# A change to a kernel

A Trainium2 kernel in Tile. Each change is traced through the code before it is run; then its result is given, and at the end why.

## The inputs

From the reference program:

~~~python
kernel_name = 'mk_decoder_postln_d1_seqx_r4_27f9b8'
~~~

The reference program's inputs, by name, type and shape:

~~~text
x: float32 [2, 1024, 256]
ctx_1024: float32 [2, 77, 256]
L0_attn_Wq: float32 [256, 1024]
L0_attn_Wk: float32 [256, 1024]
L0_attn_Wv: float32 [256, 1024]
L0_attn_Wo: float32 [1024, 256]
L0_attn_bo: float32 [256]
L0_xattn_w_q: float32 [256, 1024]
L0_xattn_w_k: float32 [256, 1024]
L0_xattn_w_v: float32 [256, 1024]
L0_xattn_w_o: float32 [1024, 256]
L0_ffn_w_r: float32 [256, 1]
L0_ffn_b_r: float32 [1]
L0_ffn_W1: float32 [256, 1024]
L0_ffn_b1: float32 [1024]
L0_ffn_W2: float32 [1024, 256]
L0_ffn_b2: float32 [256]
~~~

## The kernel

This version passes the check below. Parts that the changes do not touch are left out, as marked.

~~~python
from contextlib import ExitStack
import concourse.bass as bass
import concourse.tile as tile
from concourse import mybir
from concourse._compat import with_exitstack
from concourse.masks import make_causal_mask, make_identity, make_upper_triangular
F32 = mybir.dt.float32
U32 = mybir.dt.uint32
AF = mybir.ActivationFunctionType
ALU = mybir.AluOpType
AX = mybir.AxisListType
PSUM = bass.MemoryType.PSUM
DRAM = bass.MemoryType.DRAM
P, R32 = 128, 32
B, T, C = 2, 1024, 256
H, D = 16, 64
INNER = H * D
S = 77
FF = 1024
NT = T // P
NC = C // P
NP = INNER // P
NF = FF // P
NB = 512
KEEP = T // 2
SCALE = D**-0.5
EPS = 1e-5
MASKED = -1e30
# ... lines 29 to 52 left out
):
    nc = tc.nc
    V, A, G, TE = nc.vector, nc.scalar, nc.gpsimd, nc.tensor
    const = ctx.enter_context(tc.tile_pool(name="const", bufs=1))
    xpool = ctx.enter_context(tc.tile_pool(name="x", bufs=2))
    work = ctx.enter_context(tc.tile_pool(name="work", bufs=2))
    small = ctx.enter_context(tc.tile_pool(name="small", bufs=4))
    dram = ctx.enter_context(tc.tile_pool(name="dram", bufs=2, space=DRAM))
    turn = [0]
    def evacuate(dst, src):
        turn[0] ^= 1
        if turn[0]:
            V.tensor_copy(dst, src)
        else:
            A.copy(dst, src)
    ident = const.tile([P, P], F32)
    make_identity(nc, ident)
    causal = const.tile([P, P], F32)
    make_causal_mask(nc, causal, MASKED)
    neg_half = const.tile([P, 1], F32)
    G.memset(neg_half, -0.5)
    ones = const.tile([P, P], F32)
    G.memset(ones, 1.0)
    earlier = const.tile([P, P], F32)
    make_upper_triangular(nc, earlier, diag=False)
    place = const.tile([P, NT], F32)
    G.iota(place, [[P, NT]], 0, 1, allow_small_or_imprecise_dtypes=True)
    def load_wide(w, tag):
        t = wpool.tile([P, NC, INNER], F32, tag=tag, name=f"w_{tag}")
        nc.sync.dma_start(t, w.rearrange("(c p) n -> p c n", p=P))
        return t
    def load_tall(w):
        t = wpool.tile([P, NP, C], F32, tag="tall", name="w_tall", bufs=2)
        nc.sync.dma_start(t, w.rearrange("(c p) n -> p c n", p=P))
        return t
    def load_x(b):
        t = xpool.tile([P, NT, C + 1], F32, tag="x", name=f"x_{b}")
        nc.sync.dma_start(t[:, :, :C], x[b].rearrange("(t p) c -> p t c", p=P))
        G.iota(t[:, :, C], [[P, NT]], b * T, 1, allow_small_or_imprecise_dtypes=True)
        return t
    def transposed_tile(dst, src, i, pool):
        pt = pool.tile([P, NC, P], F32, tag="t", name="pt_x")
        for c in range(NC):
            TE.transpose(pt[:, c, :], src[:, i, c * P : (c + 1) * P], ident)
        evacuate(dst[:, :, i * P : (i + 1) * P], pt)
    def layernorm(dst, y):
        st = small.tile([P, 6], F32, tag="st", name="st")
        V.bn_stats(st, y)
        mv = small.tile([P, 2], F32, tag="mv", name="mv", bufs=8)
        V.bn_aggr(mv, st)
        ve = small.tile([P, 1], F32, tag="ve", name="ve", bufs=8)
        V.tensor_scalar(ve, mv[:, 1:2], EPS, None, ALU.add)
        rs = small.tile([P, 1], F32, tag="rs", name="rs", bufs=8)
        G.tensor_tensor(rs, ve, neg_half, ALU.pow)
        return lambda: V.tensor_scalar(dst, y, mv[:, 0:1], rs, ALU.subtract, ALU.mult)
    def project_tile(attn_t, cols, w, pool, tag):
        po = pool.tile([P, C], F32, tag=tag, name="po_proj")
        for c in range(NP):
            TE.matmul(po, attn_t[:, c, cols], w[:, c, :], start=(c == 0), stop=(c == NP - 1))
        return po
    bo = const.tile([P, C], F32)
    b2 = const.tile([P, C], F32)
    b_r = const.tile([P, 1], F32)
    b1 = const.tile([P, NF], F32)
    w_r = const.tile([P, C], F32)
    cx = const.tile([S, B, C], F32)
# ... lines 119 to 121 left out
    with (
        tc.tile_pool(name="early1", bufs=1) as e1,
        tc.tile_pool(name="early2", bufs=2) as e2,
        tc.tile_pool(name="self2", bufs=2) as s2,
        tc.tile_pool(name="self1", bufs=1) as s1,
        tc.tile_pool(name="ps_s", bufs=2, space=PSUM) as ps_s,
        tc.tile_pool(name="ring", bufs=4, space=PSUM) as ring,
    ):
        cos = e1.tile([P, T], F32, name="cos")
        sin = e1.tile([P, T], F32, name="sin")
        fence = s1.tile([P, T], F32, name="fence")
        G.memset(fence[:, : T - P], 0.0)
        G.tensor_copy(fence[:, T - P :], causal)
        wo = s1.tile([P, NP, C], F32, name="wo")
        p_t = s1.tile([P, (NT + 1) * NT, P], F32, name="pT")
        attn_d = [dram.tile([NP, P, T], F32, tag="attn", name="attn_d") for _ in range(B)]
        x_ts = {}
        xs = [xpool.tile([P, NT, C + 1], F32, tag="x", name="x_0")]
        def load(t, src):
            return lambda: nc.sync.dma_start(t, src)
        later = {
# ... lines 143 to 151 left out
        def turn_x(b, first, last):
            if b not in x_ts:
                x_ts[b] = e1.tile([P, NC, T], F32, tag="xT", name=f"xT_{b}")
            for i in range(first, last):
                transposed_tile(x_ts[b], xs[b], i, ring)
        swapped = lambda t: t.rearrange("(h two) i n -> h two (i n)", two=2)
        class Pair:
            def __init__(self, n):
                self.n, (self.b, self.hp) = n, keys[n]
                self.pp, self.raw, self.turned, self.p, self.spans = {}, {}, {}, {}, {}
                self.w = self.kq = self.v = self.out = None
            def weights(self):
                if self.w is not None:
                    return
                self.w = e2.tile([P, NC, 3, P], F32, tag="w", name="w_pair")
                cols = slice(self.hp * P, (self.hp + 1) * P)
                for i, w in enumerate((L0_attn_Wk, L0_attn_Wq, L0_attn_Wv)):
                    nc.sync.dma_start(self.w[:, :, i, :], w.rearrange("(c p) n -> p c n", p=P)[:, :, cols])
            def project(self, of, n):
                if self.kq is None:
                    self.kq = s2.tile([P, 2, T], F32, tag="kq", name="kq")
                toks = slice(n * NB, (n + 1) * NB)
                pp = self.pp[of, n] = ring.tile([P, NB], F32, tag="t", name="pp_kq")
                for c in range(NC):
                    TE.matmul(
                        pp, self.w[:, c, "kq".index(of), :], x_ts[self.b][:, c, toks],
                        start=(c == 0), stop=(c == NC - 1),
                    )
            def evacuated(self, of, n):
                if n not in self.raw:
                    self.raw[n] = e2.tile([P, 2, NB], F32, tag="raw", name="raw")
                A.copy(self.raw[n][:, "kq".index(of), :], self.pp[of, n])
            def swap(self, n):
                self.turned[n] = e2.tile([P, 2, NB], F32, tag="turned", name="turned")
                src, dst = swapped(self.raw[n]), swapped(self.turned[n])
                for i in range(2):
                    nc.sync.dma_start(dst[:, i, :], src[:, 1 - i, :])
            def twice(self, table, n):
                return table[:, n * NB : (n + 1) * NB].unsqueeze(1).to_broadcast([P, 2, NB])
            def cosine(self, n, E=G):
                E.tensor_tensor(self.kq[:, :, n * NB : (n + 1) * NB], self.raw[n], self.twice(cos, n), ALU.mult)
            def sine(self, n, E=G):
                E.tensor_tensor(self.turned[n], self.turned[n], self.twice(sin, n), ALU.mult)
            def rotated(self, n, E=G):
                dst = self.kq[:, :, n * NB : (n + 1) * NB]
                E.tensor_tensor(dst, dst, self.turned[n], ALU.add)
            def values(self, n):
                pv = self.pp["v", n] = ring.tile([P, NT // 2, P], F32, tag="t", name="pp_v")
                for i in range(NT // 2):
                    toks = slice((n + i) * P, (n + i + 1) * P)
                    for c in range(NC):
                        TE.matmul(
                            pv[:, i, :], x_ts[self.b][:, c, toks], self.w[:, c, 2, :],
                            start=(c == 0), stop=(c == NC - 1),
                        )
            def kept(self, n):
                if self.v is None:
                    self.v = e1.tile([P, NT, P], F32, tag="v", name="v")
                    self.v_d = dram.tile([R32, K4, P], F32, tag="v", name="v_d")
                A.copy(self.v[:, n : n + NT // 2, :], self.pp["v", n])
            def spread(self):
                for r in range(4):
                    nc.sync.dma_start(
                        self.v_d.rearrange("k (n r) d -> r k n d", r=4)[r], self.v[r * R32 : (r + 1) * R32, :, :]
                    )
            def copies(self):
                self.v4 = s1.tile([P, K4, P], F32, tag="v4", name="v4")
                for r in range(4):
                    nc.scalar.dma_start(self.v4[r * R32 : (r + 1) * R32, :, :], self.v_d)
            def scores(self, g):
                if g == 0:
                    self.sums = small.tile([P, 2, NT], F32, tag="sums", name="sums")
                spans, at = [], 0
                self.ps = [ps_s.tile([P, T], F32, tag="s", name="ps_scores") for _ in range(2)]
                for t in groups[g]:
                    end = at + (t + 1) * P
                    spans.append((t, slice(at, end)))
                    m = at
                    while m < end:
                        e = min(m - m % NB + NB, end)
                        for j in range(2):
                            rows = slice(j * D, (j + 1) * D)
                            TE.matmul(
                                self.ps[j][:, m:e], self.kq[rows, 1, t * P : (t + 1) * P],
                                self.kq[rows, 0, m - at : e - at], start=True, stop=True,
                            )
                        m = e
                    at = end
                self.spans[g] = spans
            def least(self, g, j):
                p = self.p[g, j] = s2.tile([P, T], F32, tag="p", name="p", bufs=5)
                neg = self.p[g, j, 0] = small.tile([P, len(groups[g])], F32, tag="neg", name="neg", bufs=6)
                for i, (t, span) in enumerate(self.spans[g]):
                    V.tensor_tensor_reduce(
                        p[:, span], self.ps[j][:, span], fence[:, T - (t + 1) * P :],
                        -SCALE, -MASKED, ALU.add, ALU.min, neg[:, i : i + 1],
                    )
            def exponentials(self, g, j):
                p, neg = self.p[g, j], self.p[g, j, 0]
                for i, (t, span) in enumerate(self.spans[g]):
                    A.activation(
                        p[:, span], p[:, span], AF.Exp, bias=neg[:, i : i + 1], scale=-1.0,
                        accum_out=self.sums[:, j, t : t + 1],
                    )
            def turn(self, g, j):
                for t, span in self.spans[g]:
                    first = (t, NT * (t + 1))[j]
                    step = (NT, 1)[j]
                    V.transpose(
                        p_t[:, first : first + t * step + 1 : step, :],
                        self.p[g, j][:, span].rearrange("p (n k) -> p n k", k=P),
                    )
            def sums_row(self):
                self.pr = ring.tile([2 * NT, P], F32, tag="t", name="pr_sums")
                TE.transpose(self.pr, self.sums.rearrange("p j t -> p (j t)"), ident)
            def inverse(self):
                self.inv = small.tile([2 * NT, P], F32, tag="inv", name="inv", bufs=2)
                V.reciprocal(self.inv, self.pr)
            def flat(self):
                self.inv_d = dram.tile([2, NT * P], F32, tag="inv", name="inv_d")
                nc.sync.dma_start(self.inv_d.rearrange("j (t q) -> (j t) q", q=P), self.inv)
            def along(self):
                self.over = s1.tile([P, NT, P], F32, tag="over", name="over")
                for j in range(2):
                    nc.sync.dma_start(
                        self.over[j * D : (j + 1) * D, :, :].rearrange("p t q -> p (t q)"),
                        self.inv_d[j, :].partition_broadcast(D),
                    )
            def output(self, n):
                if n == 0:
                    self.po = [ring.tile([P, NT, R32], F32, tag="t", name="po_self") for _ in range(4)]
# ... lines 283 to 295 left out
            def gathered(self, r):
                if self.out is None:
                    self.out = s2.tile([P, NT, P], F32, tag="out", name="out_pair")
                A.copy(self.out[:, :, r * R32 : (r + 1) * R32], self.po[r])
            def gathered_scaled(self, r):
                if self.out is None:
                    self.out = s2.tile([P, NT, P], F32, tag="out", name="out_pair")
                span = slice(r * R32, (r + 1) * R32)
                V.tensor_tensor(self.out[:, :, span], self.po[r], self.over[:, :, span], ALU.mult)
            def scaled(self):
                G.tensor_tensor(self.out, self.out, self.over, ALU.mult)
            def store(self):
                nc.sync.dma_start(
                    attn_d[self.b][self.hp], self.out.rearrange("p t q -> p (t q)")
                )
        class Closing:
            def __init__(self, b, i):
                self.b, self.i, self.y = b, i, None
            def load(self):
                i = self.i
                if self.b == 0:
                    self.n, at = NP, s2.tile([P, NP, P], F32, tag="at", name="attnT")
                else:
                    self.n, tag = NP - 1, ("raw", "turned", "raw", "turned", "at", "at")[i % 6]
                    at = (s2 if tag == "at" else e2).tile(
                        [P, NP, P] if tag == "at" else [P, 2, NB], F32, tag=tag, name="attnT"
                    )
                    if tag != "at":
                        at = at.rearrange("p i (c t) -> p (i c) t", t=P)
                self.at = at
                nc.sync.dma_start(
                    at[:, : self.n, :],
                    attn_d[self.b].rearrange("c p t -> p c t")[:, : self.n, i * P : (i + 1) * P],
                )
            def project(self):
                self.xb = work.tile([P, C], F32, tag="xb", name="xb", bufs=6)
                G.tensor_tensor(self.xb, xs[self.b][:, self.i, :C], bo, ALU.add)
                if (self.b, self.i) == (0, NT - 1):
                    self.po = ps_s.tile([P, T], F32, tag="s", name="po_proj")[:, :C]
                else:
                    self.po = ring.tile([P, C], F32, tag="t", name="po_proj")
                for c in range(NP):
                    of = self.at[:, c, :] if c < self.n else pairs[-1].out[:, self.i, :]
                    TE.matmul(self.po, of, wo[:, c, :], start=(c == 0), stop=(c == NP - 1))
            def keep(self):
                self.y = work.tile([P, C], F32, tag="y", name="y", bufs=6)
                A.copy(self.y, self.po)
                self.po = self.y
            def norm(self):
                if self.y is None:
                    self.y = work.tile([P, C], F32, tag="y", name="y", bufs=6)
                V.tensor_tensor(self.y, self.po, self.xb, ALU.add)
                self.finish = layernorm(xs[self.b][:, self.i, :C], self.y)
# ... lines 349 to 395 left out
        ending = """
# ... lines 397 to 399 left out
            15R00 15X11 15S2 14V6 14V7 15X10 15T20 15T21 14O0 15R01 15S3 14O3 5C 15R10 15l 15X21 13M 15T30 15X20
            15T31 15R11 15R21 15X30 15R20 15X31 15R30 14O1 13W 15S4 14Q 15T41 15T40 5U 15R31 14I 14O2 15X41
            15X40 6A 6C 15R40 15R41 15Q 15I 5Y 6U 15V0 14D 4Z 14B 6Y 15V1 15V2 15V3 7A 15V4 5Z 14M 15V5 7C 15V6
            6Z 14W 15D 15B 0f 1f 15V7 15O3 15O0 15O1 2f 15O2 0F 1F 0g 2F 0z 1g 1z 7U 2g 3f 2z 3F 3g 7Y 3z 4f 4F
            4g 7Z 5f 6f 7f 5F 6F 5g 6g 7F 4z 7g 5z 6z 7z
        """
        closings = [[Closing(b, i) for i in range(NT)] for b in range(B)]
# ... lines 407 to 412 left out
        def do(n, step):
            if (n, step) in done or not 0 <= n < (NT if step in closing else len(keys)):
                return
            if step in closing:
                b, act = closing[step]
                act(closings[b][n])
            elif step == "H":
                self_x.turn()
            elif step == "h":
                self_x.keep()
            else:
                if step[0] == "P" and n == NP and not any((n, s) in done for s, _ in steps if s[0] == "P"):
                    turn_x(1, 0, NT)
                if n == last and step[0] == "O":
                    pairs[n].gathered_scaled(int(step[1]))
                elif n == 0 and step in ("c0", "s0", "a0"):
                    {"c": pairs[0].cosine, "s": pairs[0].sine, "a": pairs[0].rotated}[step[0]](0, V)
                else:
                    acts[step[0]](pairs[n], step[1:])
                if step == "W":
                    for f in later.get(n, ()):
                        f()
            done.add((n, step))
        def follow(text):
            for item in text.split():
                step = item.lstrip("0123456789")
                do(int(item[: -len(step)]), step)
        class Second:
            def turn(self):
                self.pt = []
                for i in range(NH, NT, 2):
                    pt = ring.tile([P, NC, 2, P], F32, tag="t", name="pt_x")
                    for k in range(2):
                        for c in range(NC):
                            TE.transpose(pt[:, c, k, :], xs[0][:, i + k, c * P : (c + 1) * P], ident)
                    self.pt.append(pt)
            def keep(self):
                for i, pt in zip(range(NH, NT, 2), self.pt):
                    A.copy(
                        x_ts[0][:, :, i * P : (i + 2) * P], pt.rearrange("p c k q -> p c (k q)")
                    )
        NH = NT // 2
# ... lines 455 to 486 left out
    HS = H * S
    NK = -(-HS // P)
    wpool = ctx.enter_context(tc.tile_pool(name="weights", bufs=1))
    c1 = ctx.enter_context(tc.tile_pool(name="cross1", bufs=1))
    c2 = ctx.enter_context(tc.tile_pool(name="cross2", bufs=2))
    ps_x = ctx.enter_context(tc.tile_pool(name="ps_x", bufs=2, space=PSUM))
    ring = ctx.enter_context(tc.tile_pool(name="ring2", bufs=4, space=PSUM))
    wqk = c1.tile([P, NC, B, H, S], F32, name="wqk")
    packed = [c1.tile([P, NK, C], F32, name=f"packed_{b}") for b in range(B)]
    with tc.tile_pool(name="prepare", bufs=1) as c0:
        wk = load_wide(L0_xattn_w_k, "wk")
        wv = load_wide(L0_xattn_w_v, "wv")
        wq = load_wide(L0_xattn_w_q, "wq")
        wo = load_tall(L0_xattn_w_o)
        cx_t = c0.tile([P, NC, B, S], F32, name="cxT")
        for b in range(B):
            pt = ring.tile([P, NC, S], F32, tag="t", name="pt_cx")
            for c in range(NC):
                TE.transpose(pt[:, c, :], cx[:, b, c * P : (c + 1) * P], ident[:S, :S])
            evacuate(cx_t[:, :, b, :], pt)
        def context(w, name):
            t = c0.tile([P, NP, B, S], F32, name=name)
            for hp in range(NP):
                pk = ring.tile([P, B, S], F32, tag="t", name="pp_k2")
                for c in range(NC):
                    TE.matmul(
                        pk.rearrange("p b s -> p (b s)"),
                        w[:, c, hp * P : (hp + 1) * P],
                        cx_t[:, c, :, :].rearrange("p b s -> p (b s)"),
                        start=(c == 0), stop=(c == NC - 1),
                    )
                evacuate(t[:, hp, :, :], pk)
            return t
        k_t = context(wk, "kT")
        v_t = context(wv, "vT")
        wq_t = c0.tile([P, NP, C], F32, name="wqT")
        for h2 in range(0, NP, 2):
            pt = ring.tile([P, 2, C], F32, tag="t", name="pt_w")
            for i in range(2):
                for c in range(NC):
                    TE.transpose(
                        pt[:, i, c * P : (c + 1) * P], wq[:, c, (h2 + i) * P : (h2 + i + 1) * P], ident
                    )
            evacuate(wq_t[:, h2 : h2 + 2, :], pt)
        for c in range(NC):
            for h0 in range(0, NP, 3):
                n = min(3, NP - h0)
                pa = ps_x.tile([P, 2, NB], F32, tag="sx", name="ps_wqk")
                for i in range(n):
                    for j in range(2):
                        rows = slice(j * D, (j + 1) * D)
                        TE.matmul(
                            pa[:, j, i * B * S : (i + 1) * B * S], wq_t[rows, h0 + i, c * P : (c + 1) * P],
                            k_t[rows, h0 + i, :, :].rearrange("p b s -> p (b s)"), start=True, stop=True,
                        )
                for b in range(B):
                    dst = wqk[:, c, b, 2 * h0 : 2 * (h0 + n), :].rearrange("p (n j) s -> p j n s", j=2)
                    of = pa[:, :, : n * B * S].rearrange("p j (n b s) -> p j n b s", n=n, b=B)[:, :, :, b, :]
                    if b == 0:
                        V.tensor_scalar(dst, of, SCALE, None, ALU.mult)
                    else:
                        A.mul(dst, of, SCALE)
        vo_d = dram.tile([B, HS, C], F32, tag="vo", name="vo_d", bufs=1)
        for b in range(B):
            vo = c0.tile([S, H, C], F32, name=f"vo_{b}")
            for h0 in range(0, NP, 2):
                pb = ps_x.tile([S, 2, 2, C], F32, tag="sx", name="ps_vo")
                for i in range(2):
                    for j in range(2):
                        rows = slice(j * D, (j + 1) * D)
                        TE.matmul(pb[:, j, i, :], v_t[rows, h0 + i, b, :], wo[rows, h0 + i, :], start=True, stop=True)
                for i in range(2):
                    evacuate(vo[:, 2 * (h0 + i) : 2 * (h0 + i) + 2, :], pb[:, :, i, :])
            nc.sync.dma_start(vo_d[b].rearrange("(h s) c -> s h c", s=S), vo)
        full = HS // P
        for b, t in enumerate(packed):
            nc.sync.dma_start(t[:, :full, :], vo_d[b, : full * P, :].rearrange("(k p) c -> p k c", p=P))
            nc.sync.dma_start(t[: HS - full * P, full, :], vo_d[b, full * P :, :])
        w1 = load_wide(L0_ffn_W1, "wk")
        w2 = load_tall(L0_ffn_W2)
    HH = H // 2
    Q = HH // 2
    NK2 = KEEP // P
    fp = ctx.enter_context(tc.tile_pool(name="ffn", bufs=2))
    f1 = ctx.enter_context(tc.tile_pool(name="ffn1", bufs=1))
    rows = out.rearrange("b t c -> (b t) c")
    sync = mybir.DependencyInfo(mybir.DependencyClass.Sync, mybir.DependencyReason.DATA)
    def disjoint(ins, group):
        tc.declare_no_dep(ins.ins, group=group, reason="other rows")
        tc.add_to_no_dep_group(group, ins.ins)
        return ins.ins
    class Router:
        def __init__(self, b):
            self.b, self.x2, self.scattered = b, x1s[b], []
            self.route = fp.tile([P, NT], F32, tag="route", name="route")
            self.count = fp.tile([P, NT], F32, tag="count", name="count")
            self.sums = [fp.tile([P, 4 + NT], F32, tag=f"sum{i}", name="sums") for i in range(4)]
            for t in self.sums:
                G.memset(t, 0.0)
            self.every = f1.tile([P, T], F32, tag="every", name="every")
            self.comp = dram.tile([T, C + 1], F32, tag="comp", name="comp")
        def weigh(self, i):
            dead = fp.tile([P, C], F32, tag="dead", name="dead")
            V.tensor_tensor_reduce(
                dead, self.x2[:, i, :C], w_r, 1.0, b_r, ALU.mult, ALU.add, self.route[:, i : i + 1]
            )
        def spread(self, first, last):
            for m in range(first, last, 4):
                e = min(m + 4, last)
                pt = ring.tile([P, 4, P], F32, tag="t", name="pt_r")
                for i in range(m, e):
                    TE.transpose(pt[:, i - m, :], self.route[:, i : i + 1].to_broadcast([P, P]), ident)
                A.copy(self.every[:, m * P : e * P], pt[:, : e - m, :].rearrange("p i n -> p (i n)"))
        def reach(self, i, first, last):
            dead = fp.tile([P, T], F32, tag="reach", name="reach")
            V.tensor_scalar(
                dead[:, : (last - first) * P], self.every[:, first * P : last * P], self.route[:, i : i + 1],
                self.count[:, i : i + 1] if first else 0.0, ALU.is_ge, ALU.add,
                accum_out=self.count[:, i : i + 1],
            )
        def select(self):
            s0, s1, s2, s3 = self.sums
            V.tensor_scalar(s0[:, 4:], self.count, KEEP - 0.5, None, ALU.is_lt)
            for src, dst, n in ((s0, s1, 1), (s1, s2, 2), (s2, s3, 4)):
                V.tensor_tensor(dst[:, 4:], src[:, 4:], src[:, 4 - n : 4 + NT - n], ALU.add)
        def slots(self):
            s0, s3 = self.sums[0], self.sums[3]
            pp = ring.tile([P, NT + 1], F32, tag="t", name="pp_slot")
            TE.matmul(pp, ones, s3[:, 3:], start=True, stop=False)
            TE.matmul(pp[:, :NT], earlier, s0[:, 4:], start=False, stop=True)
            self.above = fp.tile([P, NT + 1], F32, tag="above", name="above")
            V.tensor_copy(self.above, pp)
            ahead, number = self.above[:, :NT], self.above[:, NT : NT + 1]
            rest = fp.tile([P, NT], F32, tag="rest", name="rest")
            V.scalar_tensor_tensor(rest, place, number, ahead, ALU.add, ALU.subtract)
            less = fp.tile([P, NT], F32, tag="less", name="less")
            V.tensor_tensor(less, ahead, rest, ALU.subtract)
            V.tensor_tensor(less, less, s0[:, 4:], ALU.mult)
            self.slot = fp.tile([P, NT], U32, tag="slot", name="slot")
            V.tensor_tensor(self.slot, rest, less, ALU.add)
        def scatter(self, first, last):
            for i in range(first, last):
                ins = G.indirect_dma_start(
                    self.comp[:, :], bass.IndirectOffsetOnAxis(ap=self.slot[:, i : i + 1], axis=0),
                    self.x2[:, i, :], None,
                )
                self.scattered.append(disjoint(ins, f"comp{self.b}"))
        def load(self):
            self.left = fp.tile([P, NK2], U32, tag="left", name="left")
            V.tensor_scalar(self.left, place[:, :NK2], self.above[:, NT : NT + 1], None, ALU.is_ge)
            self.kept, self.rows = [], []
            for h in range(2):
                t = f1.tile([P, NK2, C + 1], F32, tag=f"kept{h}", name="kept")
                ins = nc.sync.dma_start(
                    t, self.comp[h * KEEP : (h + 1) * KEEP, :].rearrange("(j p) c -> p j c", p=P)
                )
                for of in self.scattered:
                    tc.add_manual_dep(ins.ins, of.name, sync, reason="all rows are there")
                self.kept.append(t)
        def numbers(self):
            for t in self.kept:
                r = fp.tile([P, NK2], U32, tag="rows", name="rows", bufs=4)
                V.tensor_copy(r, t[:, :, C])
                self.rows.append(r)
        def write(self, h, j, z):
            ins = G.indirect_dma_start(
                rows, bass.IndirectOffsetOnAxis(ap=self.rows[h][:, j : j + 1], axis=0), z, None
            )
            disjoint(ins, "out")
        def turn(self):
            self.x_t = f1.tile([P, NC, KEEP], F32, tag="x2T", name="x2T")
            for j in range(NK2):
                pt = ring.tile([P, NC, P], F32, tag="t", name="pt_x")
                for c in range(NC):
                    TE.transpose(pt[:, c, :], self.kept[0][:, j, c * P : (c + 1) * P], ident)
                A.copy(self.x_t[:, :, j * P : (j + 1) * P], pt)
        def hidden(self, f0):
            if f0 == 0:
                self.h_t = f1.tile([P, NF, KEEP], F32, tag="h", name="hT")
            ph = ps_x.tile([P, 2, NB], F32, tag="sx", name="pp_h")
            for f in (f0, f0 + 1):
                for c in range(NC):
                    TE.matmul(
                        ph[:, f - f0, :], w1[:, c, f * P : (f + 1) * P], self.x_t[:, c, :],
                        start=(c == 0), stop=(c == NC - 1),
                    )
            for f in (f0, f0 + 1):
                A.activation(self.h_t[:, f, :], ph[:, f - f0, :], AF.Gelu, bias=b1[:, f : f + 1])
        def layer(self, j):
            po = ring.tile([P, C], F32, tag="t", name="po_ffn")
            for f in range(NF):
                TE.matmul(
                    po, self.h_t[:, f, j * P : (j + 1) * P], w2[:, f, :], start=(f == 0), stop=(f == NF - 1)
                )
            x2 = self.kept[0][:, j, :C]
            y = fp.tile([P, C], F32, tag="yf", name="y", bufs=5)
            V.tensor_tensor(y, po, b2, ALU.add)
            V.copy_predicated(y, self.left[:, j : j + 1].to_broadcast([P, C]), x2)
            V.tensor_tensor(y, y, x2, ALU.add)
            return self.finish(0, j, y)
        def finish(self, h, j, y):
            last = layernorm(y, y)
            def write():
                last()
                self.write(h, j, y)
            return write
        def skipped(self, j):
            x2 = self.kept[1][:, j, :C]
            y = fp.tile([P, C], F32, tag="yf", name="y", bufs=5)
            V.tensor_tensor(y, x2, x2, ALU.add)
            return self.finish(1, j, y)
    routers = [Router(b) for b in range(B)]
    class Tile_:
        def __init__(self, b, i):
            self.b, self.i = b, i
            self.x1 = x1s[b][:, i, :C]
        def turn(self):
            self.x_t = c2.tile([P, NC, P], F32, tag="x1T", name="x1T")
            pt = ring.tile([P, NC, P], F32, tag="t", name="pt_x")
            for c in range(NC):
                TE.transpose(pt[:, c, :], self.x1[:, c * P : (c + 1) * P], ident)
            A.copy(self.x_t, pt)
        def scores(self, hh):
            if hh == 0:
                self.e = c2.tile([P, H, S], F32, tag="e", name="e")
            ps = ps_x.tile([P, 2, NB], F32, tag="sx", name="ps_cross")
            for g in range(2):
                h = hh * HH + g * Q
                for c in range(NC):
                    TE.matmul(
                        ps[:, g, : Q * S], self.x_t[:, c, :],
                        wqk[:, c, self.b, h : h + Q, :].rearrange("p h s -> p (h s)"),
                        start=(c == 0), stop=(c == NC - 1),
                    )
            sc = ps[:, :, : Q * S].rearrange("p g (h s) -> p g h s", h=Q)
            top = small.tile([P, 2, Q], F32, tag="top2", name="top2")
            V.tensor_reduce(top, sc, AX.X, ALU.max, negate=True)
            e = self.e[:, hh * HH : (hh + 1) * HH, :]
            V.tensor_tensor(
                e.rearrange("p (g h) s -> p g h s", g=2), sc,
                top.unsqueeze(3).to_broadcast([P, 2, Q, S]), ALU.add,
            )
            A.activation(e, e, AF.Exp)
        def weights(self, hh):
            e = self.e[:, hh * HH : (hh + 1) * HH, :]
            sums = small.tile([P, HH], F32, tag="sums2", name="sums2")
            V.tensor_reduce(sums, e, AX.X, ALU.add)
            inv = small.tile([P, HH], F32, tag="inv2", name="inv2")
            V.reciprocal(inv, sums)
            G.tensor_tensor(e, e, inv.unsqueeze(2).to_broadcast([P, HH, S]), ALU.mult)
        def transposes(self):
            self.p_t = c2.tile([P, NK, P], F32, tag="pT2", name="pT2")
            e = self.e.rearrange("p h s -> p (h s)")
            for m in range(0, NK, 4):
                n = min(4, NK - m)
                pt = ring.tile([P, 4, P], F32, tag="t", name="pt_p2")
# ... lines 743 to 750 left out
        def output(self):
            po = ring.tile([P, C], F32, tag="t", name="po_cross")
            for k in range(NK):
                w = min(P, HS - k * P)
                TE.matmul(po, self.p_t[:w, k, :], packed[self.b][:w, k, :], start=(k == 0), stop=(k == NK - 1))
            y = work.tile([P, C], F32, tag="y", name="y", bufs=6)
            V.tensor_tensor(y, po, self.x1, ALU.add)
            last = layernorm(self.x1, y)
            def close():
                last()
                routers[self.b].weigh(self.i)
            return close
    tiles = [Tile_(b, i) for b in range(B) for i in range(NT)]
    r0, r1 = routers
    L = NT - 2
    def reaches(r, tiles_, first, last):
        for i in tiles_:
            r.reach(i, first, last)
    def reached(r):
        reaches(r, range(L), L, NT)
        reaches(r, range(L, NT), 0, NT)
        r.select()
    midway = {
        L + 1: lambda: r0.spread(0, L), NT + 1: lambda: r0.spread(L, NT), NT + 3: r0.slots,
        NT + L + 1: lambda: (r0.turn(), r1.spread(0, L)),
    }
    at_end = {
        NT - 1: lambda: reaches(r0, range(0, 3), 0, L), NT: lambda: reaches(r0, range(3, L), 0, L),
        NT + 1: lambda: reaches(r0, range(L), L, NT),
        NT + 2: lambda: (reaches(r0, range(L, NT), 0, NT), r0.select()),
        NT + 3: lambda: r0.scatter(0, 4), NT + 4: lambda: r0.scatter(4, NT), NT + 5: r0.load,
        NT + 6: r0.numbers, NT + 7: lambda: (r0.hidden(0), reaches(r1, range(L), 0, L)),
    }
    with tc.manual_schedule(engines={TE.engine, V.engine, A.engine}):
        tiles[0].turn()
        tiles[1].turn()
        for hh in range(2):
            tiles[0].scores(hh)
        for hh in range(2):
            tiles[0].weights(hh)
        for s in range(B * NT + 1):
            if s + 1 < B * NT:
# ... lines 793 to 826 left out
_INS = [
# ... lines 828 to 831 left out
def _rope_tables():
    import numpy as np
    inv_freq = np.float32(1.0) / np.float32(10000.0) ** (np.arange(0, D, 2, dtype=np.float32) / np.float32(D))
    ang = np.arange(T, dtype=np.float32)[:, None] * inv_freq[None, :].astype(np.float32)
    cos = np.repeat(np.cos(ang).T, 2, axis=0)
    sin = np.repeat(np.sin(ang).T, 2, axis=0)
    sin[0::2] *= -1
    two = lambda a: np.ascontiguousarray(np.concatenate([a, a]).astype(np.float32))
    return {"rope_cos": two(cos), "rope_sin": two(sin)}
def kernel(**inputs):
# ... lines 842 to 847 left out
    for name, a in given.items():
        arrays[f"in_{name}_dram"] = a
        args.append(nc.dram_tensor(f"in_{name}_dram", a.shape, mybir.dt.from_np(a.dtype), kind="ExternalInput").ap())
    args.append(nc.dram_tensor("out_0_dram", (B, T, C), F32, kind="ExternalOutput").ap())
# ... lines 852 to 856 left out
~~~

## The check

Each version is built for the chip and then run in the instruction-level simulator with its race detector on. The run must end, and the outputs must be finite and agree with the reference within bounds. A version can fail by a data race, a semaphore race, a deadlock, NaN or inf, wrong values, a read of memory that it has not written, or a refusal by the build. The simulator fills memory that was never written with NaN and refuses most reads of bytes that still belong to an earlier tile. Tile gives a tile its slot at its first write; tiles of one tag take their slots in the order in which the code first writes them, while other ready work may be reordered; a deadlock over slots is found when the kernel is built.

## Change 1, to the kernel above

~~~diff
--- before.py
+++ after.py
@@ -82,7 +82,7 @@
         nc.sync.dma_start(t, w.rearrange("(c p) n -> p c n", p=P))
         return t
     def load_tall(w):
-        t = wpool.tile([P, NP, C], F32, tag="tall", name="w_tall", bufs=2)
+        t = wpool.tile([P, NP, C], F32, tag="tall", name="w_tall")
         nc.sync.dma_start(t, w.rearrange("(c p) n -> p c n", p=P))
         return t
     def load_x(b):
@@ -119,16 +119,18 @@
     keys = [(b, hp) for b in range(B) for hp in range(NP)]
     groups = [(3, 1, 0), (4, 2), (5,), (6,), (7,)]
     K4 = T // R32
+    early = ctx.enter_context(ExitStack())
+    e1 = early.enter_context(tc.tile_pool(name="early1", bufs=1, side="right"))
+    e2 = early.enter_context(tc.tile_pool(name="early2", bufs=2, side="right"))
     with (
-        tc.tile_pool(name="early1", bufs=1) as e1,
-        tc.tile_pool(name="early2", bufs=2) as e2,
         tc.tile_pool(name="self2", bufs=2) as s2,
         tc.tile_pool(name="self1", bufs=1) as s1,
         tc.tile_pool(name="ps_s", bufs=2, space=PSUM) as ps_s,
         tc.tile_pool(name="ring", bufs=4, space=PSUM) as ring,
     ):
-        cos = e1.tile([P, T], F32, name="cos")
-        sin = e1.tile([P, T], F32, name="sin")
+        cx_t = e1.tile([P, NC, B, S], F32, name="cxT")
+        cos = e1.tile([P, T], F32, tag="cos", name="cos")
+        sin = e1.tile([P, T], F32, tag="sin", name="sin")
         fence = s1.tile([P, T], F32, name="fence")
         G.memset(fence[:, : T - P], 0.0)
         G.tensor_copy(fence[:, T - P :], causal)
@@ -312,20 +314,22 @@
             def __init__(self, b, i):
                 self.b, self.i, self.y = b, i, None
             def load(self):
-                i = self.i
+                i, n = self.i, 1
                 if self.b == 0:
                     self.n, at = NP, s2.tile([P, NP, P], F32, tag="at", name="attnT")
                 else:
-                    self.n, tag = NP - 1, ("raw", "turned", "raw", "turned", "at", "at")[i % 6]
-                    at = (s2 if tag == "at" else e2).tile(
-                        [P, NP, P] if tag == "at" else [P, 2, NB], F32, tag=tag, name="attnT"
-                    )
-                    if tag != "at":
-                        at = at.rearrange("p i (c t) -> p (i c) t", t=P)
-                self.at = at
+                    self.n, n = NP - 1, (2, 0, 2, 0, 1, 1, 2, 0)[i]
+                    if n == 0:
+                        self.at = closings[1][i - 1].whole[:, :, P:]
+                        return
+                    if n == 2:
+                        at = s2.tile([P, 2, T], F32, tag="kq", name="attnT").rearrange("p i (c t) -> p (i c) t", t=2 * P)
+                    else:
+                        at = s2.tile([P, NP, P], F32, tag="at", name="attnT")
+                self.whole, self.at = at, at[:, :, :P]
                 nc.sync.dma_start(
                     at[:, : self.n, :],
-                    attn_d[self.b].rearrange("c p t -> p c t")[:, : self.n, i * P : (i + 1) * P],
+                    attn_d[self.b].rearrange("c p t -> p c t")[:, : self.n, i * P : (i + n) * P],
                 )
             def project(self):
                 self.xb = work.tile([P, C], F32, tag="xb", name="xb", bufs=6)
@@ -399,8 +403,8 @@
             15S0 13B 15w 15s1 15T01 15a1 14V0 15T00 15X01 14V1 14V2 5A 12W 15S1 14V3 14V4 15T10 15T11 15X00 14V5
             15R00 15X11 15S2 14V6 14V7 15X10 15T20 15T21 14O0 15R01 15S3 14O3 5C 15R10 15l 15X21 13M 15T30 15X20
             15T31 15R11 15R21 15X30 15R20 15X31 15R30 14O1 13W 15S4 14Q 15T41 15T40 5U 15R31 14I 14O2 15X41
-            15X40 6A 6C 15R40 15R41 15Q 15I 5Y 6U 15V0 14D 4Z 14B 6Y 15V1 15V2 15V3 7A 15V4 5Z 14M 15V5 7C 15V6
-            6Z 14W 15D 15B 0f 1f 15V7 15O3 15O0 15O1 2f 15O2 0F 1F 0g 2F 0z 1g 1z 7U 2g 3f 2z 3F 3g 7Y 3z 4f 4F
+            15X40 6A 6C 15R40 15R41 15Q 15I 5Y 6U 0N 15V0 14D 4Z 14B 6Y 15V1 15V2 15V3 7A 15V4 5Z 14M 15V5 7C 0n 15V6
+            6Z 14W 15D 15B 0f 1f 15V7 15O3 15O0 15O1 2f 15O2 0F 1F 0g 2F 0z 1g 1z 7U 1N 2g 3f 2z 3F 3g 7Y 3z 4f 4F
             4g 7Z 5f 6f 7f 5F 6F 5g 6g 7F 4z 7g 5z 6z 7z
         """
         closings = [[Closing(b, i) for i in range(NT)] for b in range(B)]
@@ -420,6 +424,10 @@
                 self_x.turn()
             elif step == "h":
                 self_x.keep()
+            elif step == "N":
+                load_cross(n)
+            elif step == "n":
+                turn_context()
             else:
                 if step[0] == "P" and n == NP and not any((n, s) in done for s, _ in steps if s[0] == "P"):
                     turn_x(1, 0, NT)
@@ -437,6 +445,31 @@
             for item in text.split():
                 step = item.lstrip("0123456789")
                 do(int(item[: -len(step)]), step)
+        half = INNER // 2
+        wide, tall = {}, []
+        def load_cross(n):
+            if n == 0:
+                wide["k"] = [e1.tile([P, NC, INNER], F32, tag="xT", name="w_k2")]
+                wide["q"] = [e2.tile([P, NC, half], F32, tag="turned", name="w_q2") for _ in range(2)]
+                todo = (("k", L0_xattn_w_k), ("q", L0_xattn_w_q))
+            else:
+                wide["v"] = [e2.tile([P, NC, half], F32, tag="raw", name="w_v2") for _ in range(2)]
+                tall.extend(e1.tile([P, NP // 2, C], F32, tag=tag, name="w_o2") for tag in ("cos", "sin"))
+                todo = (("v", L0_xattn_w_v),)
+            for name, w in todo:
+                at = 0
+                for t in wide[name]:
+                    m = t.shape[2]
+                    nc.scalar.dma_start(t, w.rearrange("(c p) n -> p c n", p=P)[:, :, at : at + m])
+                    at += m
+            for i, t in enumerate(tall):
+                nc.scalar.dma_start(t, L0_xattn_w_o.rearrange("(c p) n -> p c n", p=P)[:, i * NP // 2 : (i + 1) * NP // 2, :])
+        def turn_context():
+            pt = ps_s.tile([P, T], F32, tag="s", name="pt_cx")[:, : NC * B * S].rearrange("p (c b s) -> p c b s", c=NC, b=B)
+            for b in range(B):
+                for c in range(NC):
+                    TE.transpose(pt[:, c, b, :], cx[:, b, c * P : (c + 1) * P], ident[:S, :S])
+            A.copy(cx_t, pt)
         class Second:
             def turn(self):
                 self.pt = []
@@ -486,89 +519,86 @@
         x1s = xs
     HS = H * S
     NK = -(-HS // P)
-    wpool = ctx.enter_context(tc.tile_pool(name="weights", bufs=1))
-    c1 = ctx.enter_context(tc.tile_pool(name="cross1", bufs=1))
-    c2 = ctx.enter_context(tc.tile_pool(name="cross2", bufs=2))
-    ps_x = ctx.enter_context(tc.tile_pool(name="ps_x", bufs=2, space=PSUM))
-    ring = ctx.enter_context(tc.tile_pool(name="ring2", bufs=4, space=PSUM))
+    def pool(name, bufs, **more):
+        return ctx.enter_context(tc.tile_pool(name=name, bufs=bufs, reuse_waits="tile", **more))
+    c1 = pool("cross1", 1)
+    c2 = pool("cross2", 2)
+    ps_x = pool("ps_x", 2, space=PSUM)
+    ring = pool("ring2", 4, space=PSUM)
     wqk = c1.tile([P, NC, B, H, S], F32, name="wqk")
     packed = [c1.tile([P, NK, C], F32, name=f"packed_{b}") for b in range(B)]
-    with tc.tile_pool(name="prepare", bufs=1) as c0:
-        wk = load_wide(L0_xattn_w_k, "wk")
-        wv = load_wide(L0_xattn_w_v, "wv")
-        wq = load_wide(L0_xattn_w_q, "wq")
-        wo = load_tall(L0_xattn_w_o)
-        cx_t = c0.tile([P, NC, B, S], F32, name="cxT")
-        for b in range(B):
-            pt = ring.tile([P, NC, S], F32, tag="t", name="pt_cx")
+    vo_d = dram.tile([B, HS, C], F32, tag="vo", name="vo_d", bufs=1)
+    class Prepare:
+        def __init__(self):
+            self.held = ExitStack()
+            self.pool = self.held.enter_context(tc.tile_pool(name="prepare", bufs=1, reuse_waits="tile"))
+        def context(self, of):
+            t = self.pool.tile([P, NP, B, S], F32, name=f"{of}T")
+            for h2 in range(0, NP, 2):
+                pk = ring.tile([P, 2, B, S], F32, tag="t", name=f"pp_{of}2")
+                for i in range(2):
+                    w, hp = wide[of], h2 + i
+                    m = NP // len(w)
+                    for c in range(NC):
+                        TE.matmul(
+                            pk[:, i, :, :].rearrange("p b s -> p (b s)"),
+                            w[hp // m][:, c, hp % m * P : (hp % m + 1) * P],
+                            cx_t[:, c, :, :].rearrange("p b s -> p (b s)"),
+                            start=(c == 0), stop=(c == NC - 1),
+                        )
+                evacuate(t[:, h2 : h2 + 2, :, :], pk)
+            return t
+        def turn(self):
+            self.wq_t = self.pool.tile([P, NP, C], F32, name="wqT")
+            for h2 in range(0, NP, 2):
+                pt = ring.tile([P, 2, C], F32, tag="t", name="pt_w")
+                w = wide["q"][h2 * 2 // NP]
+                for i in range(2):
+                    hp = (h2 + i) % (NP // 2)
+                    for c in range(NC):
+                        TE.transpose(pt[:, i, c * P : (c + 1) * P], w[:, c, hp * P : (hp + 1) * P], ident)
+                evacuate(self.wq_t[:, h2 : h2 + 2, :], pt)
+        def fold_keys(self, k_t):
             for c in range(NC):
-                TE.transpose(pt[:, c, :], cx[:, b, c * P : (c + 1) * P], ident[:S, :S])
-            evacuate(cx_t[:, :, b, :], pt)
-        def context(w, name):
-            t = c0.tile([P, NP, B, S], F32, name=name)
-            for hp in range(NP):
-                pk = ring.tile([P, B, S], F32, tag="t", name="pp_k2")
-                for c in range(NC):
-                    TE.matmul(
-                        pk.rearrange("p b s -> p (b s)"),
-                        w[:, c, hp * P : (hp + 1) * P],
-                        cx_t[:, c, :, :].rearrange("p b s -> p (b s)"),
-                        start=(c == 0), stop=(c == NC - 1),
-                    )
-                evacuate(t[:, hp, :, :], pk)
-            return t
-        k_t = context(wk, "kT")
-        v_t = context(wv, "vT")
-        wq_t = c0.tile([P, NP, C], F32, name="wqT")
-        for h2 in range(0, NP, 2):
-            pt = ring.tile([P, 2, C], F32, tag="t", name="pt_w")
-            for i in range(2):
-                for c in range(NC):
-                    TE.transpose(
-                        pt[:, i, c * P : (c + 1) * P], wq[:, c, (h2 + i) * P : (h2 + i + 1) * P], ident
-                    )
-            evacuate(wq_t[:, h2 : h2 + 2, :], pt)
-        for c in range(NC):
-            for h0 in range(0, NP, 3):
-                n = min(3, NP - h0)
-                pa = ps_x.tile([P, 2, NB], F32, tag="sx", name="ps_wqk")
-                for i in range(n):
-                    for j in range(2):
-                        rows = slice(j * D, (j + 1) * D)
-                        TE.matmul(
-                            pa[:, j, i * B * S : (i + 1) * B * S], wq_t[rows, h0 + i, c * P : (c + 1) * P],
-                            k_t[rows, h0 + i, :, :].rearrange("p b s -> p (b s)"), start=True, stop=True,
-                        )
-                for b in range(B):
-                    dst = wqk[:, c, b, 2 * h0 : 2 * (h0 + n), :].rearrange("p (n j) s -> p j n s", j=2)
-                    of = pa[:, :, : n * B * S].rearrange("p j (n b s) -> p j n b s", n=n, b=B)[:, :, :, b, :]
-                    if b == 0:
-                        V.tensor_scalar(dst, of, SCALE, None, ALU.mult)
-                    else:
-                        A.mul(dst, of, SCALE)
-        vo_d = dram.tile([B, HS, C], F32, tag="vo", name="vo_d", bufs=1)
-        for b in range(B):
-            vo = c0.tile([S, H, C], F32, name=f"vo_{b}")
+                for h0 in range(0, NP, 3):
+                    n = min(3, NP - h0)
+                    pa = ps_x.tile([P, 2, NB], F32, tag="sx", name="ps_wqk")
+                    for i in range(n):
+                        for j in range(2):
+                            rows = slice(j * D, (j + 1) * D)
+                            TE.matmul(
+                                pa[:, j, i * B * S : (i + 1) * B * S], self.wq_t[rows, h0 + i, c * P : (c + 1) * P],
+                                k_t[rows, h0 + i, :, :].rearrange("p b s -> p (b s)"), start=True, stop=True,
+                            )
+                    for b in range(B):
+                        dst = wqk[:, c, b, 2 * h0 : 2 * (h0 + n), :].rearrange("p (n j) s -> p j n s", j=2)
+                        of = pa[:, :, : n * B * S].rearrange("p j (n b s) -> p j n b s", n=n, b=B)[:, :, :, b, :]
+                        if b == 0:
+                            V.tensor_scalar(dst, of, SCALE, None, ALU.mult)
+                        else:
+                            A.mul(dst, of, SCALE)
+        def fold_values(self, v_t, b):
+            vo = self.pool.tile([S, H, C], F32, name=f"vo_{b}")
+            heads = vo.rearrange("s (n j) c -> s n j c", j=2)
             for h0 in range(0, NP, 2):
-                pb = ps_x.tile([S, 2, 2, C], F32, tag="sx", name="ps_vo")
+                pb = [ring.tile([S, 2, C], F32, tag="t", name="ps_vo") for _ in range(2)]
                 for i in range(2):
                     for j in range(2):
                         rows = slice(j * D, (j + 1) * D)
-                        TE.matmul(pb[:, j, i, :], v_t[rows, h0 + i, b, :], wo[rows, h0 + i, :], start=True, stop=True)
-                for i in range(2):
-                    evacuate(vo[:, 2 * (h0 + i) : 2 * (h0 + i) + 2, :], pb[:, :, i, :])
+                        n = h0 + i
+                        TE.matmul(
+                            pb[j][:, i, :], v_t[rows, n, b, :], tall[n * 2 // NP][rows, n % (NP // 2), :],
+                            start=True, stop=True,
+                        )
+                for j in range(2):
+                    A.copy(heads[:, h0 : h0 + 2, j, :], pb[j])
+            full = HS // P
             nc.sync.dma_start(vo_d[b].rearrange("(h s) c -> s h c", s=S), vo)
-        full = HS // P
-        for b, t in enumerate(packed):
-            nc.sync.dma_start(t[:, :full, :], vo_d[b, : full * P, :].rearrange("(k p) c -> p k c", p=P))
-            nc.sync.dma_start(t[: HS - full * P, full, :], vo_d[b, full * P :, :])
-        w1 = load_wide(L0_ffn_W1, "wk")
-        w2 = load_tall(L0_ffn_W2)
+            nc.sync.dma_start(packed[b][:, :full, :], vo_d[b, : full * P, :].rearrange("(k p) c -> p k c", p=P))
+            nc.sync.dma_start(packed[b][: HS - full * P, full, :], vo_d[b, full * P :, :])
     HH = H // 2
     Q = HH // 2
     NK2 = KEEP // P
-    fp = ctx.enter_context(tc.tile_pool(name="ffn", bufs=2))
-    f1 = ctx.enter_context(tc.tile_pool(name="ffn1", bufs=1))
     rows = out.rearrange("b t c -> (b t) c")
     sync = mybir.DependencyInfo(mybir.DependencyClass.Sync, mybir.DependencyReason.DATA)
     def disjoint(ins, group):
@@ -695,7 +725,6 @@
             y = fp.tile([P, C], F32, tag="yf", name="y", bufs=5)
             V.tensor_tensor(y, x2, x2, ALU.add)
             return self.finish(1, j, y)
-    routers = [Router(b) for b in range(B)]
     class Tile_:
         def __init__(self, b, i):
             self.b, self.i = b, i
@@ -761,7 +790,6 @@
                 routers[self.b].weigh(self.i)
             return close
     tiles = [Tile_(b, i) for b in range(B) for i in range(NT)]
-    r0, r1 = routers
     L = NT - 2
     def reaches(r, tiles_, first, last):
         for i in tiles_:
@@ -770,26 +798,46 @@
         reaches(r, range(L), L, NT)
         reaches(r, range(L, NT), 0, NT)
         r.select()
-    midway = {
-        L + 1: lambda: r0.spread(0, L), NT + 1: lambda: r0.spread(L, NT), NT + 3: r0.slots,
-        NT + L + 1: lambda: (r0.turn(), r1.spread(0, L)),
-    }
-    at_end = {
-        NT - 1: lambda: reaches(r0, range(0, 3), 0, L), NT: lambda: reaches(r0, range(3, L), 0, L),
-        NT + 1: lambda: reaches(r0, range(L), L, NT),
-        NT + 2: lambda: (reaches(r0, range(L, NT), 0, NT), r0.select()),
-        NT + 3: lambda: r0.scatter(0, 4), NT + 4: lambda: r0.scatter(4, NT), NT + 5: r0.load,
-        NT + 6: r0.numbers, NT + 7: lambda: (r0.hidden(0), reaches(r1, range(L), 0, L)),
-    }
     with tc.manual_schedule(engines={TE.engine, V.engine, A.engine}):
+        first = Prepare()
+        k_t = first.context("k")
+        first.turn()
         tiles[0].turn()
         tiles[1].turn()
+        first.fold_keys(k_t)
+        v_t = first.context("v")
         for hh in range(2):
             tiles[0].scores(hh)
+        first.fold_values(v_t, 0)
         for hh in range(2):
             tiles[0].weights(hh)
+        for hh in range(2):
+            tiles[1].scores(hh)
+        first.fold_values(v_t, 1)
+        for hh in range(2):
+            tiles[1].weights(hh)
+        first.held.close()
+        early.close()
+        fp = pool("ffn", 2)
+        f1 = pool("ffn1", 1)
+        wpool = pool("weights", 1)
+        w1 = load_wide(L0_ffn_W1, "wk")
+        w2 = load_tall(L0_ffn_W2)
+        routers = [Router(b) for b in range(B)]
+        r0, r1 = routers
+        midway = {
+            L + 1: lambda: r0.spread(0, L), NT + 1: lambda: r0.spread(L, NT), NT + 3: r0.slots,
+            NT + L + 1: lambda: (r0.turn(), r1.spread(0, L)),
+        }
+        at_end = {
+            NT - 1: lambda: reaches(r0, range(0, 3), 0, L), NT: lambda: reaches(r0, range(3, L), 0, L),
+            NT + 1: lambda: reaches(r0, range(L), L, NT),
+            NT + 2: lambda: (reaches(r0, range(L, NT), 0, NT), r0.select()),
+            NT + 3: lambda: r0.scatter(0, 4), NT + 4: lambda: r0.scatter(4, NT), NT + 5: r0.load,
+            NT + 6: r0.numbers, NT + 7: lambda: (r0.hidden(0), reaches(r1, range(L), 0, L)),
+        }
         for s in range(B * NT + 1):
-            if s + 1 < B * NT:
+            if 1 < s + 1 < B * NT:
                 for hh in range(2):
                     tiles[s + 1].scores(hh)
                 for hh in range(2):
~~~

### Trace

1. The hunks in order.
- `load_tall`: tag "tall" drops to one slot; only `w2` still uses it.
- `e1`, `e2` move to an `ExitStack` `early` with `side="right"`, and now outlive the `with` block.
- New `cx_t` [128,2,2,77] in `e1`; `cos`, `sin` get explicit tags.
- `Closing.load`: batch 1 uses tags "kq" and "at" of `s2`, two token tiles per "kq" load; DMA end becomes `(i + n) * P`.
- `ending`: adds `0N`, `0n`, `1N`.
- `do`: dispatches "N" and "n".
- `load_cross`, `turn_context`: cross weights go into tags "xT", "turned", "raw", "cos", "sin"; one PSUM tile of tag "s".
- Pools get `reuse_waits="tile"`; the preparation becomes `Prepare`, with PSUM tag "t" for `pk`, `pt`, `pb`.
- `fp`, `f1`, `wpool`, routers and tables move inside the manual schedule; loop guard becomes `1 < s + 1`.

2. `Closing.load`, batch 1. A "kq" tile is [128,2,1024]; `t=2*P` gives c=4, so the view is [128,8,256].
- i=0: n=2, writes `at[:, :7, :]` from columns 0:256; shapes [128,7,256] agree. `self.at` is columns 0:128.
- i=1: n=0, `closings[1][0].whole[:, :, 128:]` holds tokens 128:256. `0f` precedes `1f`.
- i=4, 5: n=1, tag "at", one tile each.
- i=6: columns 768:1024; i=7 takes the upper half, `6f` before `7f`.
Row 7 is never written; `project` reads `self.at[:, c, :] if c < self.n`, with n=7, which closes that read. Batch 0 keeps n=1 and behaves as before.

3. Slots of "kq" (2). They hold pairs 14 and 15. `0f` needs pair 14's release, `2f` pair 15's; the last score step `15S4` is issued before both. `6f` needs closing 0's tile, read by the projections of closings 0 and 1, `0F 1F`, both earlier than `6f`. The table mapping letters to methods is left out; f, F are taken as load and project from their order. No cycle forms on "kq".

4. `0N`. The "xT" slot is 2·1024·4 = 8192 B; `w_k2` [128,2,1024] is 8192 B. Each "turned" slot is 2·512·4 = 4096 B, as is `w_q2` [128,2,512]. These tiles stay live until `Prepare`, so a later tile of these tags first written in `ending` would have to wait for `Prepare` and could deadlock. Are there any? `turn_x(1, 0, NT)` runs at pair 8, and batch-1 closings no longer use "raw" or "turned". Pair 15's `15s1`, `15a1` sit at the head of the printed string. The DMAs issue on the ScalarE queue and wait for readers of `x_ts[1]` and `turned`, all traced earlier. `do(0,"N")` passes the range test, and (0,"N"), (1,"N"), (0,"n") are distinct keys.

5. `1N`. Two "raw" tiles of 4096 B; `w_o2` [128,4,256] is 4096 B, equal to `cos` [128,1024]. `i * NP // 2` gives 0:4 and 4:8. At n=0 `tall` is empty, so the last loop does nothing. The last readers of `cos`, `sin`, `raw` are pair 15's `cosine` and `sine`, issued well before.

6. `0n`. `pt` uses 2·2·77 = 308 fp32 columns, 1232 B, inside the first bank. Offsets are 0, 154, 77, 231 elements, fp32 aligned. Does tag "s" (2 slots) have room? `15S4` took both; they free at `15R40 15R41`. `7C` takes one as `po_proj`, whose reader comes at `7U`, later than `0n`. `0n` takes the other and `A.copy(cx_t, pt)` frees it. No later "s" tile is printed. `cx` is read earlier than before; its load is in `later`, keyed on "W" steps, and those lines are left out.

7. `context("k")`: `len(w)`=1, m=8, so hp=7 reads `w[0][:, c, 896:1024]`. `context("v")`: m=4, hp=5 reads `w[1][:, c, 128:256]`, global columns 640:768 = 5·128 onward. `pk` is 308 fp32, one bank. Group i=0 ends before group i=1 starts. The Trainium skill, "PSUM — Partial Sum Buffer", states that a first matmul clears bits and not data, so the finished i=0 sum survives.

8. `turn`: h2=2 gives `wide["q"][0]`, hp 2, 3; h2=4 gives index 1, hp 0, 1, global 4, 5; h2=6 gives hp 2, 3. `pt` is 512 fp32, one bank. `fold_keys` is the old block, run after `k_t` and `wq_t` are written.

9. `fold_values`. Rows j=0 and j=1 are different row tiles; the same page warns against such writes sharing a bank. `pb[0]` and `pb[1]` are two live tiles, each 2·256·4 = 2048 B, so each j owns a bank. n=5 reads `tall[1][rows, 1, :]`, chunk 5. `heads[:, h0:h0+2, j, :]` is head 2n+j, matching `(h s)` in `vo_d`. full = 1232 // 128 = 9, remainder 80 rows. `packed[b]` is loaded from `vo_d[b]` after its store, both tracked tiles, and first read in `output` inside the loop.

10. Slots under the manual order. Tag "t" holds at most two at once, freed by ScalarE copies traced directly behind. "x1T" (2): tiles 0, 1 are written before `fold_keys`, read in `scores`. "e" (2): tiles 0, 1 are both live; tile 2's `scores` comes at s=1, after tile 0's `transposes` if that runs at s=0, in the left-out loop body. The guard skips tile 1 only: s=0 gives 1 < 1 false, s=1 gives tile 2. PSUM is 4 + 4 = 8 banks, with `ps_s` and the first `ring` closed.

11. Names and pools. `fp`, `f1`, `w1`, `w2`, `routers` are bound before the first `Router` or `close`. Stack order: `prepare` opens last on the left and closes before `fp`; `early` closes alone on the right. SBUF during preparation: persistent pools about 38 KiB, `e1`+`e2` about 43, `c1` about 30, `c2` about 22, `prepare` 49.6 KiB (9856 + 8192 + 32768 B): roughly 183 KiB against about 208. In the first phase only `cx_t`, 1232 B, is added. Afterwards the weights shrink from 40 KiB to 16. The Trainium skill does not say what `side` does. New pools overlay freed bytes: `wqk` over `s2` while closings may still run, `fp`/`f1`/`wpool` over `prepare`. The removed block held no hand-written wait; ordering rests on tile releases.

12. Weighing. No printed line gives a wrong index, an unwritten read, a shared bank or a slot cycle. The riskiest new access is the weight DMA into the "xT", "turned", "raw", "cos", "sin" slots on the ScalarE queue; same-tag allocation, `e1.tile(..., tag="xT", name="w_k2")`, places it behind the last readers, and `early.close()` comes only after `first.fold_values(v_t, 1)`. Residual risks are a build refusal over pool order or space, then a race under `reuse_waits="tile"`. The version is expected to pass.

Verdict before the run: it passes the check (chance of passing: 72 in 100).

### Result

The version passed the check.

## Why change 1 passed

A near version failed with a data race:

~~~text
PsumBankConflict: PSUM bank conflict (core 0): PE WRITE(ps_vo_7714) and the earlier PE WRITE(ps_vo_7714) both use PSUM bank 6, partitions 0-31, and nothing orders them: the earlier instruction is PE instruction #4945 and engine PE is only synchronized with PE instructions through #4924. PSUM collision: two Tensor Engine matmuls from different row tiles (stationary operands at SBUF partitions 0 and 64, tiling mode 64x128) write the same PSUM bank quadrant (partitions 0-76 and 0-76) without ordering. The PE array runs different row tiles of one tiling mode concurrently; on trn2 this is NRT error 1004 (PSUM_COLLISION) at 4 or more fp32 columns per matmul and silently wrong sums at 1-2 columns.
[cut]
~~~

From that version to this one:

~~~diff
--- before.py
+++ after.py
@@ -580,13 +580,17 @@
         def fold_values(self, v_t, b):
             vo = self.pool.tile([S, H, C], F32, name=f"vo_{b}")
-            for h0 in range(NP):
-                pb = ring.tile([S, 2, C], F32, tag="t", name="ps_vo")
+            heads = vo.rearrange("s (n j) c -> s n j c", j=2)
+            for h0 in range(0, NP, 2):
+                pb = [ring.tile([S, 2, C], F32, tag="t", name="ps_vo") for _ in range(2)]
+                for i in range(2):
+                    for j in range(2):
+                        rows = slice(j * D, (j + 1) * D)
+                        n = h0 + i
+                        TE.matmul(
+                            pb[j][:, i, :], v_t[rows, n, b, :], tall[n * 2 // NP][rows, n % (NP // 2), :],
+                            start=True, stop=True,
+                        )
                 for j in range(2):
-                    rows = slice(j * D, (j + 1) * D)
-                    TE.matmul(
-                        pb[:, j, :], v_t[rows, h0, b, :], tall[h0 * 2 // NP][rows, h0 % (NP // 2), :],
-                        start=True, stop=True,
-                    )
-                A.copy(vo[:, 2 * h0 : 2 * h0 + 2, :], pb)
+                    A.copy(heads[:, h0 : h0 + 2, j, :], pb[j])
             full = HS // P
             nc.sync.dma_start(vo_d[b].rearrange("(h s) c -> s h c", s=S), vo)
~~~

The tightest place is `fold_values`. `rows = slice(j * D, (j + 1) * D)` starts the stationary operand `v_t[rows, n, b, :]` at partition 0 or 64, so the two values of j are two row tiles. The Trainium skill, "PSUM — Partial Sum Buffer", states that different row tiles may not write one bank at once and that software must keep them apart. The message states the same rule.

The near version wrote `pb[:, j, :]` of one tile [77, 2, 256]. That is 512 fp32, or 2048 B, a single bank holding both row tiles. This matches the message: `ps_vo_7714` twice, bank 6, operands at partitions 0 and 64, output partitions 0-76. At 256 columns per matmul it lies in the range that both sources give for error 1004.

The line that holds this version is `pb = [ring.tile([S, 2, C], F32, tag="t", name="ps_vo") for _ in range(2)]`, written as `pb[j][:, i, :]`. Each tile fills a whole bank and receives one row tile only. `heads[:, h0 : h0 + 2, j, :]` puts the result back at head 2n+j.

The original kernel was protected by layout: in `pb[:, j, i, :]` of [S, 2, 2, C], j steps 512 fp32, one bank. A chip run: not run.

The trace in hindsight. Step 9 decided it, although step 12 ranked the weight DMAs as riskier.

Step 11 is false in "`c1` about 30": `wqk` is 19712 B and `packed` 2·10240 B, together 40192 B, 39.3 KiB. The total is about 192 KiB, not "roughly 183", still under 208.

Step 10 is false in "freed by ScalarE copies": `pk` and `pt_w` go through `evacuate`, which alternates `V.tensor_copy` and `A.copy`.

Step 6 is false in "they free at `15R40 15R41`": only `least` reads `self.ps`, and since `least`, `exponentials` and `turn` must follow `scores` in that order, the printed sequence S, T, X, R makes T `least`. The two slots therefore free earlier, at `15T41 15T40`, and the conclusion for `0n` stands.

Steps 3, 4, 5 and 6 rested on the left-out letter table or `later`, and step 10 on the left-out loop body. The result settles space, pool order, slot cycles and `reuse_waits="tile"` for the build and the simulator only.

To carry over. When a PSUM tile is resized or moved to another pool and its matmuls take stationary operands from partitions 0 and 64, compute the byte offset of each row tile's output and check that different row tiles of one tiling mode do not write the same PSUM bank quadrant without ordering.
